# Running sum of squares carried across the two centring steps of the half-0 post-attention layernorm (`less` and `squares` in and under `out_proj`)

A Trainium2 kernel in Tile, reviewed for correctness before it was run.

## The reference

~~~python
import numpy as np
import jax
import jax.numpy as jnp
def _softmax(x, axis=-1):
    return jax.nn.softmax(x, axis=axis)
def _gelu(x):
    return jax.nn.gelu(x, approximate=True)
def _silu(x):
    return jax.nn.silu(x)
def _sigmoid(x):
    return jax.nn.sigmoid(x)
def _layernorm(x, axis=-1, eps=1e-05):
    m = jnp.mean(x, axis=axis, keepdims=True)
    v = jnp.var(x, axis=axis, keepdims=True)
    return (x - m) / jnp.sqrt(v + eps)
def _scatter_add(tgt, idx, src, axis=0):
    return tgt.at[idx].add(src)
def _segment_sum(src, seg, n):
    return jax.ops.segment_sum(src, seg, n)
kernel_name = 'mk_decoder_postln_d1_seqx_r2_8006dd'
def setup_inputs(seed: int=0):
    np.random.seed(seed)
    _w = jnp.asarray
    def _rec_inputs():
        import jax
        import jax.numpy as jnp
        _rk = jax.random.key(seed)
        x = 7.22e-05 + 1 * jax.random.normal(jax.random.fold_in(_rk, 1), (8, 100, 1024), jnp.float32)
        _lenS = 100 - jax.random.randint(jax.random.fold_in(_rk, 7), (8,), 0, max(1, 100 // 4) + 1, jnp.int32)
        _lenS2 = 722 - jax.random.randint(jax.random.fold_in(_rk, 8), (8,), 0, max(1, 722 // 4) + 1, jnp.int32)
        _ctx_2048P = jax.random.normal(jax.random.fold_in(_rk, 11), (8, 16, 1024), jnp.float32)
        _ctx_2048c = jax.random.dirichlet(jax.random.fold_in(_rk, 511), 0.3 * jnp.ones((16,), jnp.float32), (8, 722))
        _ctx_2048t = jnp.einsum('bsk,bkd->bsd', _ctx_2048c, _ctx_2048P)
        _ctx_2048t = _ctx_2048t * jax.lax.rsqrt(jnp.mean(jnp.square(_ctx_2048t)) + 1e-12) * 0.953939
        ctx_2048 = -0.000514642 + 1.00011 * (_ctx_2048t + 0.3 * jax.random.normal(jax.random.fold_in(_rk, 611), (8, 722, 1024), jnp.float32))
        return (x, ctx_2048)
    x, ctx_2048 = _rec_inputs()
    def _L0_attn_setup():
        import jax, jax.numpy as jnp
        import numpy as np
        H = 8
        DK = 128
        DV = 256
        EPS = 1e-05
        ROPE_BASE = 10000.0
        def _rope(x):
            B, T, h, d = x.shape
            inv_freq = 1.0 / ROPE_BASE ** (jnp.arange(0, d, 2, dtype=jnp.float32) / d)
            t = jnp.arange(T, dtype=jnp.float32)
            freqs = t[:, None] * inv_freq[None, :]
            cos = jnp.cos(freqs)[None, :, None, :]
            sin = jnp.sin(freqs)[None, :, None, :]
            x1, x2 = (x[..., :d // 2], x[..., d // 2:])
            return jnp.concatenate([x1 * cos - x2 * sin, x2 * cos + x1 * sin], axis=-1)
        key = jax.random.key(seed)
        ks = jax.random.split(key, 7)
        hidden = 1024
        B, T = (2, 1024)
        w = 0.02
        return {'hidden_states': jax.random.normal(ks[0], (B, T, hidden), jnp.float32), 'Wq': jax.random.normal(ks[1], (hidden, H * DK), jnp.float32) * w, 'Wk': jax.random.normal(ks[2], (hidden, H * DK), jnp.float32) * w, 'Wv': jax.random.normal(ks[3], (hidden, H * DV), jnp.float32) * w, 'Wg': jax.random.normal(ks[4], (hidden, H * DV), jnp.float32) * w, 'Wo': jax.random.normal(ks[5], (H * DV, hidden), jnp.float32) * w, 'g_norm_weight': jnp.ones((DV,), jnp.float32)}
    _L0_attn_all = _L0_attn_setup()
    _L0_attn_in = {k: v for k, v in _L0_attn_all.items() if k in ('Wq', 'Wk', 'Wv', 'Wg', 'Wo', 'g_norm_weight')}
    del _L0_attn_all
    def _L0_xattn_setup():
        import jax, jax.numpy as jnp
        import numpy as np
        HIDDEN = 1024
        NUM_HEADS = 16
        NUM_KV_HEADS = 4
        HEAD_DIM = 128
        ROPE_THETA = 10000.0
        EPS = 1e-06
        def rms_norm(x, w, eps=EPS):
            var = jnp.mean(jnp.square(x), axis=-1, keepdims=True)
            return x * jax.lax.rsqrt(var + eps) * w
        def rope_cache(L, head_dim, theta, dtype):
            inv_freq = 1.0 / theta ** (jnp.arange(0, head_dim, 2, dtype=jnp.float32) / head_dim)
            t = jnp.arange(L, dtype=jnp.float32)
            freqs = jnp.outer(t, inv_freq)
            emb = jnp.concatenate([freqs, freqs], -1)
            cos = jnp.cos(emb).astype(dtype)[None, :, None, :]
            sin = jnp.sin(emb).astype(dtype)[None, :, None, :]
            return (cos, sin)
        def rotate_half(x):
            x1, x2 = jnp.split(x, 2, axis=-1)
            return jnp.concatenate([-x2, x1], axis=-1)
        key = jax.random.key(seed)
        ks = jax.random.split(key, 10)
        B, L, T = (2, 1024, 256)
        q_out = NUM_HEADS * HEAD_DIM
        kv_out = NUM_KV_HEADS * HEAD_DIM
        s = lambda fan_in: 1.0 / np.sqrt(fan_in)
        return {'x': jax.random.normal(ks[0], (B, L, HIDDEN), jnp.float32), 'h_ctx_kv': jax.random.normal(ks[1], (B, T, HIDDEN), jnp.float32), 'wq': jax.random.normal(ks[2], (HIDDEN, q_out), jnp.float32) * s(HIDDEN), 'wk': jax.random.normal(ks[3], (HIDDEN, kv_out), jnp.float32) * s(HIDDEN), 'wv': jax.random.normal(ks[4], (HIDDEN, kv_out), jnp.float32) * s(HIDDEN), 'wo': jax.random.normal(ks[5], (q_out, HIDDEN), jnp.float32) * s(q_out), 'wk_ctx': jax.random.normal(ks[6], (HIDDEN, kv_out), jnp.float32) * s(HIDDEN), 'wv_ctx': jax.random.normal(ks[7], (HIDDEN, kv_out), jnp.float32) * s(HIDDEN), 'q_norm_w': jnp.ones((HEAD_DIM,), jnp.float32), 'k_norm_w': jnp.ones((HEAD_DIM,), jnp.float32)}
    _L0_xattn_all = _L0_xattn_setup()
    _L0_xattn_in = {k: v for k, v in _L0_xattn_all.items() if k in ('wq', 'wk', 'wv', 'wo', 'wk_ctx', 'wv_ctx', 'q_norm_w', 'k_norm_w')}
    del _L0_xattn_all
    def _L0_ffn_setup():
        import jax, jax.numpy as jnp
        import numpy as np
        DIM_IN = 1024
        DIM_HIDDEN = 4096
        key = jax.random.key(seed)
        k_x, k_g, k_u, k_d = jax.random.split(key, 4)
        s_in = 1.0 / np.sqrt(DIM_IN)
        s_hid = 1.0 / np.sqrt(DIM_HIDDEN)
        x = jax.random.normal(k_x, (4, 1024, DIM_IN), dtype=jnp.float32)
        w_gate = jax.random.uniform(k_g, (DIM_HIDDEN, DIM_IN), jnp.float32, -s_in, s_in)
        w_up = jax.random.uniform(k_u, (DIM_HIDDEN, DIM_IN), jnp.float32, -s_in, s_in)
        w_down = jax.random.uniform(k_d, (DIM_IN, DIM_HIDDEN), jnp.float32, -s_hid, s_hid)
        return {'x': x, 'w_gate': w_gate, 'w_up': w_up, 'w_down': w_down}
    _L0_ffn_all = _L0_ffn_setup()
    _L0_ffn_in = {k: v for k, v in _L0_ffn_all.items() if k in ('w_gate', 'w_up', 'w_down')}
    del _L0_ffn_all
    return {'x': x, 'ctx_2048': ctx_2048, 'L0_attn_Wq': _L0_attn_in['Wq'], 'L0_attn_Wk': _L0_attn_in['Wk'], 'L0_attn_Wv': _L0_attn_in['Wv'], 'L0_attn_Wg': _L0_attn_in['Wg'], 'L0_attn_Wo': _L0_attn_in['Wo'], 'L0_attn_g_norm_weight': _L0_attn_in['g_norm_weight'], 'L0_xattn_wq': _L0_xattn_in['wq'], 'L0_xattn_wk': _L0_xattn_in['wk'], 'L0_xattn_wv': _L0_xattn_in['wv'], 'L0_xattn_wo': _L0_xattn_in['wo'], 'L0_xattn_wk_ctx': _L0_xattn_in['wk_ctx'], 'L0_xattn_wv_ctx': _L0_xattn_in['wv_ctx'], 'L0_xattn_q_norm_w': _L0_xattn_in['q_norm_w'], 'L0_xattn_k_norm_w': _L0_xattn_in['k_norm_w'], 'L0_ffn_w_gate': _L0_ffn_in['w_gate'], 'L0_ffn_w_up': _L0_ffn_in['w_up'], 'L0_ffn_w_down': _L0_ffn_in['w_down']}
def reference(x, ctx_2048, L0_attn_Wq, L0_attn_Wk, L0_attn_Wv, L0_attn_Wg, L0_attn_Wo, L0_attn_g_norm_weight, L0_xattn_wq, L0_xattn_wk, L0_xattn_wv, L0_xattn_wo, L0_xattn_wk_ctx, L0_xattn_wv_ctx, L0_xattn_q_norm_w, L0_xattn_k_norm_w, L0_ffn_w_gate, L0_ffn_w_up, L0_ffn_w_down):
    import jax
    import jax.numpy as jnp
    def _L0_attn_ref(hidden_states, Wq, Wk, Wv, Wg, Wo, g_norm_weight):
        import jax, jax.numpy as jnp
        import numpy as np
        H = 8
        DK = 128
        DV = 256
        EPS = 1e-05
        ROPE_BASE = 10000.0
        def _rope(x):
            B, T, h, d = x.shape
            inv_freq = 1.0 / ROPE_BASE ** (jnp.arange(0, d, 2, dtype=jnp.float32) / d)
            t = jnp.arange(T, dtype=jnp.float32)
            freqs = t[:, None] * inv_freq[None, :]
            cos = jnp.cos(freqs)[None, :, None, :]
            sin = jnp.sin(freqs)[None, :, None, :]
            x1, x2 = (x[..., :d // 2], x[..., d // 2:])
            return jnp.concatenate([x1 * cos - x2 * sin, x2 * cos + x1 * sin], axis=-1)
        B, T, _ = hidden_states.shape
        q = (hidden_states @ Wq).reshape(B, T, H, DK)
        k = (hidden_states @ Wk).reshape(B, T, H, DK)
        v = (hidden_states @ Wv).reshape(B, T, H, DV)
        g = (hidden_states @ Wg).reshape(B, T, H, DV)
        q = _rope(q)
        k = _rope(k)
        gamma = 1.0 - jnp.exp2(-5.0 - jnp.arange(H, dtype=jnp.float32))
        idx = jnp.arange(T)
        diff = idx[:, None] - idx[None, :]
        causal = diff >= 0
        log2g = jnp.log2(gamma)[:, None, None]
        D = jnp.where(causal[None], jnp.exp2(log2g * jnp.where(causal, diff, 0)[None]), 0.0)
        scale = DK ** (-0.5)
        scores = jnp.einsum('bihd,bjhd->bhij', q * scale, k) * D[None]
        o = jnp.einsum('bhij,bjhd->bihd', scores, v)
        rms = jax.lax.rsqrt(jnp.mean(o * o, axis=-1, keepdims=True) + EPS)
        o = o * rms * g_norm_weight
        o = o * (g * jax.nn.sigmoid(g))
        return o.reshape(B, T, H * DV) @ Wo
    def _L0_xattn_ref(x, h_ctx_kv, wq, wk, wv, wo, wk_ctx, wv_ctx, q_norm_w, k_norm_w):
        import jax, jax.numpy as jnp
        import numpy as np
        HIDDEN = 1024
        NUM_HEADS = 16
        NUM_KV_HEADS = 4
        HEAD_DIM = 128
        ROPE_THETA = 10000.0
        EPS = 1e-06
        def rms_norm(x, w, eps=EPS):
            var = jnp.mean(jnp.square(x), axis=-1, keepdims=True)
            return x * jax.lax.rsqrt(var + eps) * w
        def rope_cache(L, head_dim, theta, dtype):
            inv_freq = 1.0 / theta ** (jnp.arange(0, head_dim, 2, dtype=jnp.float32) / head_dim)
            t = jnp.arange(L, dtype=jnp.float32)
            freqs = jnp.outer(t, inv_freq)
            emb = jnp.concatenate([freqs, freqs], -1)
            cos = jnp.cos(emb).astype(dtype)[None, :, None, :]
            sin = jnp.sin(emb).astype(dtype)[None, :, None, :]
            return (cos, sin)
        def rotate_half(x):
            x1, x2 = jnp.split(x, 2, axis=-1)
            return jnp.concatenate([-x2, x1], axis=-1)
        B, L, _ = x.shape
        T = h_ctx_kv.shape[1]
        rep = NUM_HEADS // NUM_KV_HEADS
        q = (x @ wq).reshape(B, L, NUM_HEADS, HEAD_DIM)
        k = (x @ wk).reshape(B, L, NUM_KV_HEADS, HEAD_DIM)
        v = (x @ wv).reshape(B, L, NUM_KV_HEADS, HEAD_DIM)
        q = rms_norm(q, q_norm_w)
        k = rms_norm(k, k_norm_w)
        k_ctx = (h_ctx_kv @ wk_ctx).reshape(B, T, NUM_KV_HEADS, HEAD_DIM)
        v_ctx = (h_ctx_kv @ wv_ctx).reshape(B, T, NUM_KV_HEADS, HEAD_DIM)
        k_ctx = rms_norm(k_ctx, k_norm_w)
        cos, sin = rope_cache(L, HEAD_DIM, ROPE_THETA, x.dtype)
        q = q * cos + rotate_half(q) * sin
        k = k * cos + rotate_half(k) * sin
        k_full = jnp.concatenate([k_ctx, k], axis=1)
        v_full = jnp.concatenate([v_ctx, v], axis=1)
        k_full = jnp.repeat(k_full, rep, axis=2)
        v_full = jnpp_repeat = jnp.repeat(v_full, rep, axis=2)
        i = jnp.arange(L)[:, None]
        j = jnp.arange(L)[None, :]
        causal = jnp.where(j > i, -jnp.inf, 0.0).astype(x.dtype)
        mask = jnp.concatenate([jnp.zeros((L, T), x.dtype), causal], axis=1)
        scale = 1.0 / np.sqrt(HEAD_DIM)
        scores = jnp.einsum('blhd,bmhd->bhlm', q, k_full) * scale + mask
        probs = jax.nn.softmax(scores, axis=-1)
        out = jnp.einsum('bhlm,bmhd->blhd', probs, v_full)
        out = out.reshape(B, L, NUM_HEADS * HEAD_DIM)
        return out @ wo
    def _L0_ffn_ref(x, w_gate, w_up, w_down):
        import jax, jax.numpy as jnp
        import numpy as np
        DIM_IN = 1024
        DIM_HIDDEN = 4096
        gate = jnp.einsum('bsd,hd->bsh', x, w_gate)
        up = jnp.einsum('bsd,hd->bsh', x, w_up)
        gated = jax.nn.silu(gate) * up
        return jnp.einsum('bsh,dh->bsd', gated, w_down)
    x = _layernorm(x + _L0_attn_ref(x, L0_attn_Wq, L0_attn_Wk, L0_attn_Wv, L0_attn_Wg, L0_attn_Wo, L0_attn_g_norm_weight), axis=-1)
    x = _layernorm(x + _L0_xattn_ref(x, ctx_2048, L0_xattn_wq, L0_xattn_wk, L0_xattn_wv, L0_xattn_wo, L0_xattn_wk_ctx, L0_xattn_wv_ctx, L0_xattn_q_norm_w, L0_xattn_k_norm_w), axis=-1)
    x = _layernorm(x + _L0_ffn_ref(x, L0_ffn_w_gate, L0_ffn_w_up, L0_ffn_w_down), axis=-1)
    return x
_drawn_inputs = setup_inputs
def setup_inputs(seed=0):
    import zlib
    import numpy as np
    out = dict(_drawn_inputs(seed))
    spreads = {'L0_attn_g_norm_weight': (1.0, 0.2),
     'L0_xattn_q_norm_w': (1.0, 0.2),
     'L0_xattn_k_norm_w': (1.0, 0.2)}
    factors = {}
    for name, (base, spread) in spreads.items():
        noise = np.random.default_rng([zlib.crc32(name.encode()), seed]).standard_normal(out[name].shape)
        drawn = base * np.exp(spread * noise) if base else spread * noise
        out[name] = jnp.asarray(drawn.astype(out[name].dtype))
    for name, factor in factors.items():
        out[name] = (out[name] * factor).astype(out[name].dtype)
    return out
~~~

## The kernel before

This version deadlocked:

~~~text
DeadlockException: Deadlock detected!
Tile s2_5042 (needed by I-5043, InstTensorTensor from kernel.py::262) is waiting for a slot of tag 's2' (without tag= or offset=, a tile's tag is its name) of pool 'ln1' (bufs=2); all of that tag's slots are held by s2_4965, s2_5038.
Tile w_5492 (needed by I-5494, InstTensorCopy from kernel.py::54) is waiting for a slot of tag 'w' (without tag= or offset=, a tile's tag is its name) of pool 'wp' (bufs=4); all of that tag's slots are held by w_5159, w_5231, w_5391, w_5457.
Tile wst_5593 (needed by I-5595, InstDMACopy from kernel.py::59) is waiting for a slot of tag 'wst' (without tag= or offset=, a tile's tag is its name) of pool 'wp' (bufs=3); all of that tag's slots are held by wst_5491, wst_5583, wst_5588.
If the tiles on a line above must be live at the same time, raise bufs= for their tag or give some of them another tag.
  line 1008, in kernel: with tile.TileContext(nc, schedule_with_timeline_sim=True) as tc:
~~~

Parts that the change does not touch are left out, as marked.

~~~python
import math
import concourse.bass as bass
import concourse.tile as tile
from concourse import bass_isa, mybir
from concourse.masks import make_identity
from concourse._compat import with_exitstack
F32 = mybir.dt.float32
FR = mybir.dt.float32r
AF = mybir.ActivationFunctionType
ALU = mybir.AluOpType
PSUM = bass.MemoryType.PSUM
DRAM = bass.MemoryType.DRAM
RED = bass_isa.ReduceOp
P = 128
B, T, D = 8, 100, 1024
NB = 4
N = NB * T
KT = D // P
QT = KT // 2
SC, SH = 722, 362
SN = [SH, SC - SH]
NC = 7
ORDER = (6, 5, 0, 1, 2, 3, 4)
# ... lines 24 to 28 left out
NKV = 4
NHID = 32
UNITS = NHID // 2
NEG = -1.0e30
WARM = 16
LN_EXP = "natural_log_exp_and_others"
@with_exitstack
def decoder_layer(ctx, tc, xT, cT, w1, wo1, w2, wo2, wc, w3, wd, gw, qw, kw, trig, dec, mask, out):
    nc = tc.nc
    def sbuf(name, bufs, side=None):
        return tc.tile_pool(name=name, bufs=bufs, side=side, reuse_waits="tile")
    cp = ctx.enter_context(sbuf("const", 1))
    wp = ctx.enter_context(sbuf("wp", 1))
    dr = ctx.enter_context(tc.tile_pool(name="dr", bufs=1, space=DRAM))
    ps = ctx.enter_context(tc.tile_pool(name="ps", bufs=1, space=PSUM))
    banks = {"a": 3, "s": 4, "v": 1}
    def bank(tag):
        return ps.tile([P, 512], F32, tag=tag, name=tag, bufs=banks[tag])
    def f32(ap):
        return ap.bitcast(F32)
    def bt(ap):
        return ap.rearrange("p (b t) -> p b t", b=NB)
    def split(dst, src):
        return split2(dst[:, 0], dst[:, 1], src)
    def split2(hi, lo, src):
        return nc.scalar.copy(hi, src), nc.vector.tensor_tensor(lo, src, f32(hi), ALU.subtract)
    def load_w(src, w=None, pinned=None):
        st = wp.tile([P, KT * P], F32, tag="wst", name="wst", bufs=3)
        if w is None:
            w = wp.tile([P, 2, KT * P], FR, tag="w", name="w", bufs=4)
        nc.sync.dma_start(out=st, in_=src)
        if pinned:
            with tc.issue_after(pinned[0].ins), tc.issue_after(pinned[1].ins):
                split(w, st)
        else:
            split(w, st)
        return w
    def load_ws(i):
        w = wp.tile([P, 2, KT * P], FR, tag="w", name="w", bufs=4)
        nc.sync.dma_start(out=f32(w), in_=f32(wcd[i]))
        return w
    pin = tc.keep_in_program_order
    def mm3(acc, lh, ll, rh, rl, start, stop, chain=False, pinned=False):
        i = nc.tensor.matmul(acc, lh, rh, start=start, stop=False, skip_group_check=chain)
        if pinned:
            pin(i)
        nc.tensor.matmul(acc, lh, rl, start=False, stop=False, skip_group_check=chain)
        nc.tensor.matmul(acc, ll, rh, start=False, stop=stop, skip_group_check=chain)
    def mmw(acc, w, k, rh, rl, start, stop, pinned=False):
        c = slice(k * P, (k + 1) * P)
        mm3(acc, w[:, 0, c], w[:, 1, c], rh, rl, start, stop, pinned=pinned)
    turn = [0]
    def acc_tag():
        turn[0] += 1
        return "as"[turn[0] % 2]
    def between(todo, k):
        if todo and k in todo:
            todo[k]()
            return True
        return False
    def proj(w, z, n=N, tag="a", todo=None):
        acc = bank(tag)[:, :n]
        for k in range(KT):
            pinned = between(todo, k)
            t = z[k // QT]
            mmw(acc, w, k, t[:, 0, k % QT, :n], t[:, 1, k % QT, :n], k == 0, k == KT - 1, pinned)
        return acc
    def ln_exp():
        tc.keep_in_program_order(nc.scalar.preload_act_table_set(LN_EXP))
    def inv_root(pool, ss, eps, n=N, pin=False, at=None):
        r = pool.tile([P, n], F32, tag="r0", name="r0") if at is None else at
        ln = nc.scalar.activation(r, ss, AF.Ln, bias=eps)
        if pin:
            tc.keep_in_program_order(ln)
        nc.scalar.activation(r, r, AF.Exp, scale=-0.5)
        q = pool.tile([P, n], F32, tag="r1", name="r1")
        nc.scalar.activation(q, r, AF.Square)
        nc.vector.scalar_tensor_tensor(q, ss, eps, q, ALU.add, ALU.mult)
        out = q if at is None else at
        nc.vector.scalar_tensor_tensor(out, q, 3.0, r, ALU.subtract, ALU.mult)
        return out
    def all_red(pool, x, tag, op=RED.add):
        y = pool.tile([P, N], F32, tag=tag, name=tag)
        nc.gpsimd.partition_all_reduce(y, x, P, op)
        return y
    def rope(pool, acc, cosw, sinw, tag="t1", op=ALU.add, swapped=None):
        t1 = pool.tile([P, N], F32, tag=tag, name=tag)
        t2 = pool.tile([P, N], F32, tag="t2", name="t2") if swapped is None else swapped
        h = P // 2
        nc.scalar.copy(t2[0:h], acc[h:P])
        nc.scalar.copy(t2[h:P], acc[0:h])
        nc.vector.tensor_tensor(bt(t1), bt(acc), cosw[:, None, :].to_broadcast([P, NB, T]), ALU.mult)
        nc.vector.tensor_tensor(bt(t2), bt(t2), sinw[:, None, :].to_broadcast([P, NB, T]), ALU.mult)
        nc.vector.tensor_tensor(t1, t1, t2, op)
        return t1
    def tokens_first(pool, acc, copied=True):
        vt = acc
        if copied:
            vt = pool.tile([P, N], F32, tag="vt", name="vt", bufs=1)
            nc.scalar.copy(vt, acc)
        tr = bank("s")
        for b in range(NB):
            nc.tensor.transpose(tr[0:T, b * P:(b + 1) * P], vt[:, b * T:(b + 1) * T], ident)
        return tr[0:T]
    o1d = dr.tile([NH1, P, 2, 2, 2, N], FR, name="o1d")
    qd = dr.tile([NKV, 4, P, B, 2, T], FR, name="qd")
    kd = dr.tile([NKV, P, B, 2, T], FR, name="kd")
    vd = dr.tile([NKV, T, B, 2, P], FR, name="vd")
    o2d = dr.tile([B, P, NKV, 4, 2, T], FR, name="o2d")
    zd = dr.tile([2, P, KT, N], F32, name="zd")
    zd2 = dr.tile([2, P, KT, N], F32, name="zd2")
    wcd = dr.tile([2 * NKV, P, 2, KT * P], FR, name="wcd")
    hd = dr.tile([QT - 1, 7, P, 2, QT, N], FR, name="hd")
    h3d = dr.tile([4, P, 2, QT, N], FR, name="h3d")
    bp = ctx.enter_context(sbuf("big", 2 * KT // QT))
    def big(shape):
        return bp.tile(shape, FR, tag="big", name="big")
    ident = cp.tile([P, P], F32, name="ident")
    make_identity(nc, ident)
    onem = cp.tile([P, P], F32, name="onem")
    nc.vector.memset(onem, 1.0 / D)
    onem7 = cp.tile([P, P], F32, name="onem7")
    nc.vector.memset(onem7, 1.0 / (D - P))
    warm = bank("v")
    for _ in range(WARM):
        nc.tensor.matmul(warm[:, 0:P], onem, onem, start=True, stop=True)
    def const(v, name):
        t = cp.tile([P, 1], F32, name=name)
        nc.vector.memset(t, v)
        return t
    eps_ln = const(1e-5, "eps_ln")
    eps_o = const(256e-5, "eps_o")
    eps_k = const(128e-6, "eps_k")
    rks = []
    for i in range(2):
        rk = cp.tile([P, 6], F32, name=f"rk{i}")
        nc.vector.memset(rk, 1.0)
        rks.append(rk)
    msk = cp.tile([P, 2, T], F32, name="msk")
    wts = cp.tile([P, 4], F32, name="wts")
    gws = cp.tile([P, 2], F32, name="gws")
    kws = cp.tile([P, 1], F32, name="kws")
    tq = cp.tile([P, 2, T], F32, name="tq")
    tk = cp.tile([P, 2, T], F32, name="tk")
    def load_constants(p, trg):
        dcy = p.tile([T, NH1, T], F32, name="dcy", bufs=1)
        nc.sync.dma_start(out=dcy, in_=dec)
        nc.sync.dma_start(out=msk, in_=mask)
        nc.sync.dma_start(out=wts[:, 0:2], in_=gw)
        nc.sync.dma_start(out=wts[:, 2:3], in_=qw)
        nc.sync.dma_start(out=wts[:, 3:4], in_=kw)
        nc.vector.tensor_scalar(gws, wts[:, 0:2], -8.0, None, ALU.mult)
        nc.vector.tensor_scalar(kws, wts[:, 3:4], -0.5 * math.sqrt(P), None, ALU.mult)
        nc.vector.tensor_scalar(tq, trg[:, 2:4], wts[:, 2:3], None, ALU.mult)
        nc.vector.tensor_scalar(tk, trg[:, 2:4], wts[:, 3:4], None, ALU.mult)
        for t in (tq, tk):
            sw = p.tile([P, T], F32, tag="vt", name="sw", bufs=1)
            nc.vector.tensor_copy(sw, t[:, 1])
            nc.vector.tensor_copy(t[0:P // 2, 1], sw[P // 2:P])
            nc.vector.tensor_copy(t[P // 2:P, 1], sw[0:P // 2])
        return dcy
    def out_proj(half, w, load_o, res, yp, ybufs, p, make_z, dst, z, steps={}):
        og = load_o(half)
        y = None
        s1 = p.tile([P, N], F32, tag="s1", name="s1", bufs=2)
        early = {}
        first = 4 if half == 0 else 1
        for ms in [range(first)] + [[m] for m in range(first, KT)]:
            accs = [bank(("aaasaaaa", "sssaaass")[half][m])[:, :N] for m in ms]
            todo = steps.get(ms[0])
            if half == 1 and KT - 1 in ms:
                todo = {QT: lambda: early.update(norm_early(y, s1, p))}
            for c in range(2):
                for m, acc in zip(ms, accs):
                    wt = load_w(w[m, c])
                    for k in range(KT):
                        kt = c * KT + k
                        pinned = between(todo, k) if c == 0 and m == ms[0] else False
                        rh, rl = og(kt)
                        a = acc if len(rh.shape) == 2 else bt(acc)
                        mmw(a, wt, k, rh, rl, kt == 0, kt == 2 * KT - 1, pinned)
            if y is None:
                y = yp.tile([P, KT, N], F32, tag="y", name="y", bufs=ybufs)
            for m, acc in zip(ms, accs):
                rs = yp.tile([P, N], F32, tag="rs", name="rs", bufs=2)
                nc.sync.dma_start(out=rs, in_=res[half, :, m])
                if early:
                    nc.vector.tensor_tensor(rs, rs, early["mean"], ALU.subtract)
                    with tc.high_priority():
                        nc.vector.tensor_tensor(y[:, m], acc, rs, ALU.add)
                else:
                    nc.vector.tensor_tensor(y[:, m], acc, rs, ALU.add)
                    add_up(s1, y, m)
        kept = {}
        def centre():
            kept["mean"] = bank("s")[:, :N]
            pin(nc.tensor.matmul(kept["mean"], onem, s1, start=True, stop=True))
        def less(ms):
            for m in ms:
                nc.vector.tensor_tensor(y[:, m], y[:, m], kept["mean"], ALU.subtract)
            sq = squares(y, p, ms)
            if "sq" in kept:
                nc.vector.tensor_tensor(sq, sq, kept["sq"], ALU.add)
            kept["sq"] = sq
        def whole():
            var = bank("v")[:, :N]
            pin(nc.tensor.matmul(var, onem, kept["sq"], start=True, stop=True))
            z.append(make_z(half))
            scaled(y, inv_root(p, var, eps_ln), lambda m: dst[half, :, m], z[half])
        def late():
            norm_late(y, early, p)
            z.append(make_z(half))
            scaled(y, inv_root(p, early["vs"], eps_ln), lambda m: dst[half, :, m], z[half])
        if half == 0:
            return {0: {QT: centre}, 1: {QT: lambda: less(range(QT))}, 2: {QT: lambda: less(range(QT, KT))},
                    4: {QT: whole}}, y
        sq = squares(y, p, [KT - 1])
        return {QT: lambda: summed(early["delta"], y[:, KT - 1], True, True),
                KT - 1: lambda: (summed(early["var"], early["sq"], True), summed(early["var"], sq, False, True), late())}, y
    def summed(acc, x, start=False, stop=False):
        pin(nc.tensor.matmul(acc, onem, x, start=start, stop=stop, skip_group_check=True))
    def add_up(s1, y, m):
        if m > 0:
            nc.vector.tensor_tensor(s1, y[:, 0] if m == 1 else s1, y[:, m], ALU.add)
    def squares(y, p, ms):
        s2 = None
        for m in ms:
            sq = p.tile([P, y.shape[2]], F32, tag="sq", name="sq", bufs=2)
            nc.scalar.activation(sq, y[:, m], AF.Square)
            if s2 is None:
                s2 = sq
            else:
                s3 = p.tile([P, y.shape[2]], F32, tag="s2", name="s2", bufs=2)
                nc.vector.tensor_tensor(s3, s2, sq, ALU.add)
                s2 = s3
        return s2
    def scaled(y, r, dst, z=None):
        for m in range(KT):
            nc.vector.scalar_tensor_tensor(y[:, m], y[:, m], -0.5, r, ALU.mult, ALU.mult)
            if z is not None:
                split(z[m // QT][:, :, m % QT], y[:, m])
            nc.sync.dma_start(out=dst(m), in_=y[:, m])
    def norm_root(y, s1, p):
        n = y.shape[2]
        mean = bank("s")[:, :n]
        pin(nc.tensor.matmul(mean, onem, s1, start=True, stop=True))
        for m in range(KT):
            nc.vector.tensor_tensor(y[:, m], y[:, m], mean, ALU.subtract)
        var = bank("v")[:, :n]
        nc.tensor.matmul(var, onem, squares(y, p, range(KT)), start=True, stop=True)
        vs = p.tile([P, n], F32, tag="vs", name="vs")
        nc.scalar.copy(vs, var)
        return inv_root(p, vs, eps_ln, n)
    def norm_early(y, s1, p):
        first = KT - 1
        mean, delta, var = bank("s")[:, :N], bank("s")[:, :N], bank("v")[:, :N]
        pin(nc.tensor.matmul(mean, onem7, s1, start=True, stop=True))
        for m in range(first):
            nc.vector.tensor_tensor(y[:, m], y[:, m], mean, ALU.subtract)
        return {"mean": mean, "delta": delta, "var": var, "sq": squares(y, p, range(first))}
    def norm_late(y, e, p):
        def less(ms):
            for m in ms:
                pin(nc.vector.tensor_tensor(y[:, m], y[:, m], e["delta"], ALU.subtract))
        e["vs"] = p.tile([P, N], F32, tag="vs", name="vs")
        nc.scalar.activation(e["vs"], e["delta"], AF.Square)
        less(range(QT))
        pin(nc.vector.tensor_tensor(e["vs"], e["var"], e["vs"], ALU.subtract))
        less(range(QT, KT))
    H = QT * P
    def load_raw(src):
        st = wp.tile([P, KT * P], F32, tag="wst", name="wst", bufs=3)
        if isinstance(src, list):
            for i, s in enumerate(src):
                nc.sync.dma_start(out=st[:, i * H:(i + 1) * H].rearrange("p (u c) -> p u c", u=QT), in_=s)
        else:
            nc.sync.dma_start(out=st, in_=src)
        return st
    def w_split(src, w=None):
        if w is None:
            w = wp.tile([P, 2, KT * P], FR, tag="w", name="w", bufs=4)
        split(w, src)
        return w
    def seven(pool, src0, src1, zb, tags, temp=None, got=None, into=None):
        r0, r1 = load_raw(src0), load_raw(src1)
        a11, a12, a21, a22 = r0[:, :H], r0[:, H:], r1[:, :H], r1[:, H:]
        x, y, z = (bank(t)[:, :N] for t in tags)
        def prod(acc, wt, b, start=True, stop=True):
            t, c = wt
            for k in range(QT):
                e = slice(c * H + k * P, c * H + (k + 1) * P)
                mm3(acc, t[:, 0, e], t[:, 1, e], zb[b][:, 0, k], zb[b][:, 1, k],
                    start and k == 0, stop and k == QT - 1, True)
        def first(acc, name):
            with tc.high_priority():
                if into is not None:
                    nc.vector.tensor_tensor(into[name], acc, into[name], ALU.add)
                    return None
                t = temp()
                nc.scalar.copy(t, acc)
            return t
        def rest(t, acc, name):
            with tc.high_priority():
                t = t if into is None else into[name]
                nc.vector.tensor_tensor(t, acc, t, ALU.add)
            if got is not None:
                got(name, t)
        ta = w_split(r0)
        v = pool.tile([P, 2 * H], F32, tag="ws", name="ws", bufs=1)
        nc.vector.tensor_tensor(v[:, :H], a21, a22, ALU.add)
        nc.vector.tensor_tensor(a21, a11, a21, ALU.subtract)
        nc.vector.tensor_tensor(a11, v[:, :H], a11, ALU.subtract)
        nc.vector.tensor_tensor(v[:, H:], a12, a11, ALU.subtract)
        yield
        prod(x, (ta, 0), "b11")
        p1 = first(x, "c11")
        td = pool.tile([P, 2, H], FR, tag="wd", name="wd", bufs=1)
        split(td, a11)
        yield
        prod(z, (ta, 1), "b21")
        rest(p1, z, "c11")
        tb = w_split(r1)
        yield
        prod(x, (td, 0), "t2", start=False)
        u2 = first(x, "c21")
        yield
        prod(y, (tb, 0), "t3")
        p7 = first(y, "c22")
        tv = w_split(v)
        yield
        prod(x, (tv, 0), "t1", start=False)
        rest(p7, x, "c22")
        yield
        prod(y, (tb, 1), "t4", start=False)
        rest(u2, y, "c21")
        yield
        prod(x, (tv, 1), "b22", start=False)
        if into is not None:
            rest(None, x, "c12")
        else:
            got("c12", x)
    def in_turn(units):
        at = sorted((7 * i + 2 * j, i) for i in range(len(units)) for j in range(-1, 7))
        started = {}
        for _, i in at:
            make, then = units[i]
            if i not in started:
                started[i] = make()
            try:
                next(started[i])
            except StopIteration:
                then()
    with sbuf("l1", 2) as p:
        def temp():
            return p.tile([P, N], F32, tag="tp", name="tp", bufs=10)
        zb = {}
        for half in range(2):
            for j in (1, 2):
                zb["b%d%d" % (j, half + 1)] = big([P, 2, QT, N])
            if half == 0:
                st = wp.tile([P, KT * P], F32, tag="wst", name="wst", bufs=3)
                w0 = wp.tile([P, 2, KT * P], FR, tag="w", name="w", bufs=4)
                for i in range(QT):
                    c = slice(2 * i * P, 2 * (i + 1) * P)
                    nc.scalar.dma_start(out=st[:, c], in_=w1[0, 0][:, c])
            for k in range(KT):
                xs = temp()
                if half == 0 and k % 2 == 0:
                    c = slice(k * P, (k + 2) * P)
                    split(w0[:, :, c], st[:, c])
                nc.sync.dma_start(out=xs, in_=xT[half, :, k])
                at = split(zb["b%d%d" % (k // QT + 1, half + 1)][:, :, k % QT], xs)
                if half == 1 and k == 5:
                    wk0 = load_w(w1[0, 1], pinned=at)
                    trg = p.tile([P, 4, T], F32, name="trg", bufs=1)
                    nc.sync.dma_start(out=trg, in_=trig)
        x = [[zb["b11"], zb["b21"]], [zb["b12"], zb["b22"]]]
        dcy = load_constants(p, trg)
        def mixed(k):
            if k == 0:
                for name in ("t1", "t2", "t3"):
                    zb[name] = p.tile([P, 2, QT, N], FR, tag="zt", name=name, bufs=3)
            r = {}
            for name, half, kk in (("b11", 0, k), ("b12", 1, k), ("b21", 0, QT + k), ("b22", 1, QT + k)):
                r[name] = temp()
                nc.sync.dma_start(out=r[name], in_=xT[half, :, kk])
            r["t3"] = temp()
            for name, dst, a, b in (("t3", "t3", "b22", "b12"), ("t1", "b12", "b12", "b11"),
                                    ("t2", "b22", "b22", "b12"), ("t4", "b21", "b21", "b22")):
                nc.vector.tensor_tensor(r[dst], r[a], r[b], ALU.subtract)
                if name == "t4":
                    r4.append(r[dst])
                else:
                    split(zb[name][:, :, k], r[dst])
        r4 = []
        HB = ((0, 0), (1, 1), (0, 1), (1, 0))
        qk, v, oo, ss = {}, {}, {}, {}
        def of_qk(half, i, acc):
            qk[half, i] = rope(p, acc, trg[:, 2 * i], trg[:, 2 * i + 1], f"qk{i}", ALU.subtract)
        def of_v(half, blk, acc, copied):
            tr = tokens_first(p, acc, copied)
            v[half, blk] = p.tile([T, NB * P], F32, tag=f"v{blk}", name="vv")
            nc.scalar.copy(v[half, blk], tr)
        def core(h):
            for half in range(2):
                q, k = qk[half, 0], qk[half, 1]
                pf = p.tile([T, NB, T], F32, tag="pf", name="pf")
                s = bt(bank("v")[0:T, :N])
                for b in range(NB):
                    e = slice(b * T, (b + 1) * T)
                    nc.tensor.matmul(s[:, b], k[:, e], q[:, e], start=True, stop=True)
                nc.vector.tensor_tensor(pf, s, dcy[:, h, None, :].to_broadcast([T, NB, T]), ALU.mult)
                ot = p.tile([P, 2, N], F32, tag="ot", name="ot")
                sq = p.tile([P, 2, N], F32, tag="sq", name="sq", bufs=1)
                for blk in range(2):
                    vv = v[half, blk]
                    o = bank("s")[:, :N]
                    for b in range(NB):
                        nc.tensor.matmul(bt(o)[:, b], vv[:, b * P:(b + 1) * P], pf[:, b], start=True, stop=True)
                    nc.scalar.activation(ot[:, blk], o, AF.Copy, scale=gws[:, blk:blk + 1])
                    nc.scalar.activation(sq[:, blk], o, AF.Square)
                nc.vector.tensor_tensor(sq[:, 0], sq[:, 0], sq[:, 1], ALU.add)
                oo[half], ss[half] = ot, all_red(p, sq[:, 0], "ss")
            w = wp.tile([P, 2, KT * P], FR, tag="w", name="w", bufs=4)
            st = load_raw(wc[h])
            nc.scalar.copy(w[:, 0], st)
            nc.scalar.activation(w[:, 1], f32(w[:, 0]), AF.Copy, scale=-1.0)
            nc.sync.dma_start(out=f32(wcd[h]), in_=f32(w))
            nc.gpsimd.dma_start(out=f32(wcd[h])[:, 1], in_=st, accum_op=ALU.add)
        def gated(h, g):
            ln_exp()
            rs = [inv_root(p, ss[half], eps_o, pin=True) for half in range(2)]
            for half, r in enumerate(rs):
# ... lines 462 to 465 left out
                of = p.tile([P, 2, N], FR, tag="of", name="of", bufs=1)
# ... lines 467 to 489 left out
        C = ("c11", "c22", "c21", "c12")
# ... lines 491 to 511 left out
    with sbuf("ln1", 1) as p:
        z1, todo = [], {}
        for half in range(2):
            todo, _ = out_proj(half, wo1, load_o1, xT, p, 2, p, lambda _: [
                z1p.tile([P, 2, QT, N], FR, tag="z", name="z") for _ in range(2)], zd, z1, todo)
# ... lines 517 to 521 left out
    def load_context(b):
        cz.clear()
        for hf in range(2):
            n = SN[hf]
            z = [big([P, 2, QT, SH]) for _ in range(2)]
            for k in range(0, KT, 2):
                cs = wp.tile([P, KT * P], F32, tag="wst", name="cs", bufs=3)
# ... lines 529 to 532 left out
    def context_keys(kv):
        kall = ka.tile([P, 2, SC + T], FR, tag="kall", name="kall")
        wk = load_ws(2 * kv)
        sq = ka.tile([P, SC], F32, tag="ksq", name="ksq", bufs=1)
        ss = ka.tile([P, 6 * P], F32, tag="kss", name="kss", bufs=1)
        row = dr.tile([6, P], F32, tag="row", name="row", bufs=2)
        nc.gpsimd.memset(ss[:, SC:], 1.0)
        def step(hf):
            n, at = SN[hf], slice(hf * SH, hf * SH + SN[hf])
            acc = proj(wk, cz[hf], n)
            nc.scalar.activation(sq[:, at], acc, AF.Square)
            nc.gpsimd.partition_all_reduce(ss[:, at], sq[:, at], P, RED.add)
            nc.scalar.activation(kall[:, 0, at], acc, AF.Copy, scale=kws)
            nc.vector.scalar_tensor_tensor(kall[:, 1, at], acc, kws, f32(kall[:, 0, at]), ALU.mult, ALU.subtract)
# ... lines 547 to 549 left out
    def context_values(kv):
        wv = load_ws(2 * kv + 1)
        vt = ka.tile([P, SC], F32, bufs=1, tag="cvt", name="cvt")
# ... lines 553 to 557 left out
    with sbuf("l2", 2) as p:
        for kv in range(NKV):
            for i0, i1 in ((0, 4), (4, 6)) if kv == 0 else ((0, 2), (2, 4), (4, 6)):
# ... lines 561 to 563 left out
                if (kv, i0) in ((1, 2), (2, 2)):
                    step, kept = context_keys(kv - 1)
                    early.append(kept)
                if (kv, i0) in ((1, 2), (2, 0), (2, 2), (3, 0)):
                    step(i0 == 0)
                for half in range(2):
                    bs = slice(half * NB, (half + 1) * NB)
                    for i in range(i0, i1):
                        acc = acc2.pop() if acc2 else proj(ws[i - i0], z1[half])
                        if i == 5:
                            tr = tokens_first(p, acc).rearrange("p (b d) -> p b d", b=NB)
                            vs = p.tile([T, NB, 2, P], FR, tag="vs", name="vs", bufs=1)
# ... lines 576 to 578 left out
                        sq = p.tile([P, N], F32, tag="sq", name="sq")
                        nc.scalar.activation(sq, acc, AF.Square)
                        ss = all_red(p, sq, "ss")
                        tb = tq if i < 4 else tk
                        t = rope(p, acc, tb[:, 0], tb[:, 1], swapped=bank("s")[:, :N])
# ... lines 584 to 586 left out
                        d = p.tile([P, NB, 2, T], FR, tag="d", name="d", bufs=3)
# ... lines 588 to 592 left out
    with sbuf("cx", 2) as p, sbuf("c1", 1) as p1:
        ph = p1.tile([P, NC, N], FR, name="ph")
        pl = p1.tile([P, NC, N], FR, name="pl")
        valls = [p1.tile([P, NC, 2, P], FR, name=f"vall{i}") for i in range(2)]
        for t in [ph[:, 0], pl[:, 0]] + [v[:, 6] for v in valls]:
            nc.gpsimd.memset(f32(t), 0.0)
        for b in range(B):
            if b > 0:
                load_context(b)
            for kv in range(NKV):
# ... lines 603 to 612 left out
                q = p.tile([P, 4, 2, T], FR, tag="q", name="q")
# ... lines 614 to 622 left out
                rr = p.tile([P, 6], F32, tag="rr", name="rr")
                with nc.allow_non_contiguous_dma("a row turned into a column"):
                    nc.sync.dma_start(out=rr, in_=row.rearrange("c p -> p c"))
                r0 = p.tile([P, 6], F32, tag="rr0", name="rr0")
                nc.scalar.activation(r0, rr, AF.Ln, bias=eps_k)
                nc.scalar.activation(r0, r0, AF.Exp, scale=-0.5)
                r1 = p.tile([P, 6], F32, tag="rr1", name="rr1")
                nc.vector.tensor_tensor(r1, r0, r0, ALU.mult)
                nc.vector.scalar_tensor_tensor(r1, rr, eps_k, r1, ALU.add, ALU.mult)
                rk = rks[kv % 2]
                nc.vector.scalar_tensor_tensor(rk[:, 0:5], r1[:, 0:5], 3.0, r0[:, 0:5], ALU.subtract, ALU.mult)
                nc.vector.scalar_tensor_tensor(rk[0:C5, 5:6], r1[0:C5, 5:6], 3.0, r0[0:C5, 5:6], ALU.subtract, ALU.mult)
                s = p1.tile([P, NC, N], F32, tag="s", name="s")
                mx = p.tile([P, N], F32, tag="mx", name="mx")
# ... lines 637 to 639 left out
                for j, c in enumerate(ORDER):
# ... lines 641 to 645 left out
                    if c >= 5:
                        nc.vector.scalar_tensor_tensor(
                            bt(sc), bt(sp), rk[:, 5:6] if c == 5 else 1.0,
                            msk[0:rows, c - 5, None, t0:].to_broadcast([rows, 4, T - t0]), ALU.mult, ALU.add)
                    else:
                        nc.scalar.activation(sc, sp, AF.Copy, scale=rk[:, c:c + 1])
# ... lines 652 to 656 left out
                sm = p.tile([P, N], F32, tag="mx", name="sm")
                for j0, j1 in ((0, 1), (1, 3), (3, 5), (5, 7)):
# ... lines 659 to 668 left out
                    for j in range(max(j0, 2), j1):
                        nc.vector.tensor_tensor(sm, s[:, 1] if j == 2 else sm, s[:, j], ALU.add)
                    if j0 == 1:
                        s6 = part(sm, 6)
                        nc.vector.tensor_tensor(s6, s6, bt(s[0:R6, 0, :N6]), ALU.add)
                sb = all_red(p, sm, "mb")
                ov = bank("v")[:, :N]
# ... lines 676 to 681 left out
                r = p.tile([P, N], F32, bufs=1, tag="r0", name="r0")
# ... lines 683 to 686 left out
                of = p.tile([P, N], F32, bufs=1, tag="ofs", name="ofs")
                nc.vector.scalar_tensor_tensor(of, ov, -1.0, r, ALU.mult, ALU.mult)
                oh = p.tile([P, 4, 2, T], FR, bufs=1, tag="oh", name="oh")
# ... lines 690 to 702 left out
    def z_tile():
        return z2p.tile([P, 2, QT, N], FR, tag="z", name="z", bufs=3)
    def f_tile():
        return fp.tile([P, 2, QT, N], FR, tag="f", name="f")
# ... lines 707 to 709 left out
    def mixed2(y):
        for name in ("t1", "t2", "t3", "t4"):
            zb[name] = big([P, 2, QT, N])
        def put(name, j, a, b):
            t = y2p.tile([P, N], F32, tag="mix", name="mix", bufs=3)
# ... lines 715 to 717 left out
        for j in range(QT):
            r = []
            for k in (j, QT + j):
                r.append(y2p.tile([P, N], F32, tag="rs", name="rs", bufs=2))
# ... lines 722 to 735 left out
    def temp():
        return sp.tile([P, N], F32, tag="s", name="s", bufs=10)
    C = ("c11", "c12", "c21", "c22")
# ... lines 739 to 752 left out
    def gated_block(u, name, acc):
        if u not in hid:
            hid[u] = ff.tile([P, 4, N], F32, tag="r", name="r")
# ... lines 756 to 759 left out
        else:
            nc.vector.tensor_tensor(at, acc, gates[u, name], ALU.mult)
        done[u] = done.get(u, 0) + 1
        if done[u] == 4:
            combine(u, r)
    done = {}
    def combine(u, r):
        h = ff.tile([P, 7, N], FR, tag="h", name="h")
# ... lines 768 to 773 left out
        t = ff.tile([P, 4, N], F32, tag="t", name="t")
# ... lines 775 to 796 left out
    def after_up(u):
# ... lines 798 to 801 left out
        elif u == UNITS - 1:
# ... lines 803 to 807 left out
            hk_slots.append(lambda: hk.tile([P, 2, QT, N], FR, tag="h", name="h", bufs=2))
# ... lines 809 to 822 left out
    def load_y(pool):
        for _ in range(2):
            m = 2 * len(y2)
            y2.append(pool.tile([P, 2, 2 * N], F32, tag="y", name="y", bufs=2))
# ... lines 827 to 842 left out
    def down_unit(q, m):
        def loads():
            if q < QT - 2:
                parts = {2: down_order[0:2], 4: down_order[2:4]}
                load_chunk(q + 1, parts.get(m, ()))
            elif m in (2, 4):
                load_last(m // 4)
# ... lines 850 to 867 left out
    def norm_last(y, s1, p, dst):
# ... lines 869 to 877 left out
        def add_block(i):
            m = first + i
            f = (KT - 1) / first
            pin(nc.vector.scalar_tensor_tensor(y[:, m], mean, -f, y[:, m], ALU.mult, ALU.add))
            pin(nc.vector.tensor_tensor(y[:, m], y[:, m], accs[i], ALU.add))
            q = p.tile([P, N], F32, tag="s2", name="s2", bufs=2)
            nc.scalar.activation(q, y[:, m], AF.Square)
# ... lines 885 to 890 left out
        for i in range(first // 2):
            nc.vector.scalar_tensor_tensor(pair(i), wide(mean), -f, pair(i), ALU.mult, ALU.add)
            sqs.append(p.tile([P, 2, N], F32, tag="sw", name="sw", bufs=3))
            nc.scalar.activation(sqs[-1], pair(i), AF.Square)
        pin(nc.vector.tensor_tensor(sqs[0], sqs[0], sqs[1], ALU.add))
        q6 = add_block(0)
        pin(nc.vector.tensor_tensor(sqs[0], sqs[0], sqs[2], ALU.add))
        prods(1, range(KT))
        q7 = add_block(1)
        pin(nc.vector.tensor_tensor(sqs[1][:, 0], sqs[0][:, 0], sqs[0][:, 1], ALU.add))
        summed(delta, y[:, KT - 2], start=True)
        summed(var, q6, start=True)
# ... lines 903 to 907 left out
        vs = p.tile([P, N], F32, tag="vs", name="vs")
# ... lines 909 to 922 left out
    with sbuf("ln3", 1, "right") as lnp:
        ws, todo = [], {}
        for half in range(2):
            y = rows(half)
            s1 = lnp.tile([P, N], F32, tag="s1", name="s1", bufs=2)
            for m in range(KT if half == 0 else KT - 2):
# ... lines 929 to 933 left out
                acc = proj(ws[m], z3[half], tag=acc_tag(), todo=todo.pop(m, None))
                nc.vector.tensor_tensor(y[:, m], y[:, m], acc, ALU.add)
                add_up(s1, y, m)
            dst = lambda m, half=half: out[:, m, half * N:(half + 1) * N]
            if half == 0:
                kept = {}
                def centred(y=y, s1=s1):
                    mean = bank("s")[:, :N]
                    pin(nc.tensor.matmul(mean, onem, s1, start=True, stop=True))
                    for m in range(KT):
                        nc.vector.tensor_tensor(y[:, m], y[:, m], mean, ALU.subtract)
                    kept["sq"] = squares(y, lnp, range(KT))
                def whole(y=y, dst=dst):
                    var = bank("v")[:, :N]
                    pin(nc.tensor.matmul(var, onem, kept["sq"], start=True, stop=True))
                    scaled(y, inv_root(lnp, var, eps_ln), dst)
                todo = {0: {QT: centred}, QT: {0: whole}}
        norm_last(y, s1, lnp, dst)
def _chunks(w, n):
    import numpy as np
    K, M = w.shape
# ... lines 955 to 975 left out
def kernel(**inputs):
# ... lines 977 to 1002 left out
    for name, arr in ins.items():
        arr = np.ascontiguousarray(arr)
        arrays["in_" + name] = arr
        args.append(nc.dram_tensor("in_" + name, arr.shape, mybir.dt.from_np(arr.dtype), kind="ExternalInput").ap())
    args.append(nc.dram_tensor("out_y", (P, KT, 2 * N), F32, kind="ExternalOutput").ap())
# ... lines 1008 to 1013 left out
~~~

## The change

The half-0 layernorm after each use of `out_proj` is spread over the matmul stream of half 1: a mean, two centring steps of four row blocks each, then the variance and scaling. The change lets `squares` start from an existing partial sum. The second centring step then continues the first step's chain, where it used to build its own chain and join the two at the end. This is meant to keep at most two `s2` tiles alive at any time, matching `bufs=2`.

~~~diff
--- before.py
+++ after.py
@@ -225,12 +225,9 @@
             pin(nc.tensor.matmul(kept["mean"], onem, s1, start=True, stop=True))
         def less(ms):
             for m in ms:
                 nc.vector.tensor_tensor(y[:, m], y[:, m], kept["mean"], ALU.subtract)
-            sq = squares(y, p, ms)
-            if "sq" in kept:
-                nc.vector.tensor_tensor(sq, sq, kept["sq"], ALU.add)
-            kept["sq"] = sq
+            kept["sq"] = squares(y, p, ms, kept.get("sq"))
         def whole():
             var = bank("v")[:, :N]
             pin(nc.tensor.matmul(var, onem, kept["sq"], start=True, stop=True))
             z.append(make_z(half))
@@ -249,10 +246,9 @@
         pin(nc.tensor.matmul(acc, onem, x, start=start, stop=stop, skip_group_check=True))
     def add_up(s1, y, m):
         if m > 0:
             nc.vector.tensor_tensor(s1, y[:, 0] if m == 1 else s1, y[:, m], ALU.add)
-    def squares(y, p, ms):
-        s2 = None
+    def squares(y, p, ms, s2=None):
         for m in ms:
             sq = p.tile([P, y.shape[2]], F32, tag="sq", name="sq", bufs=2)
             nc.scalar.activation(sq, y[:, m], AF.Square)
             if s2 is None:
~~~

## The check

The check is the build for the chip, then a run in the instruction-level simulator with its race detector on. The run must end, and the outputs must be finite and agree with the reference within bounds. The ways it can end:

A. it passes
B. a data race: two accesses to the same memory (SBUF, PSUM or DRAM) that nothing orders, a PSUM bank conflict among them
C. a semaphore race: a wait that different increments can meet, or an increment or clear that is not ordered with a wait and can change what the wait sees
D. deadlock or hang: instructions wait on each other for ever, whether the build finds the cycle, the simulator stops, or the run times out
E. NaN or inf turns up in an output or on the way
F. wrong values: finite, but they differ from the reference by more than the check allows
G. a read of memory that was never written or still holds another tile's data, or an access out of bounds
H. the build refuses the kernel: no space, an operand or instruction that the hardware rules do not allow, or a check of the builder such as low-precision accumulation
I. the chip stops the program with an error

## The review, before the run

**Slots of tag `s2` in pool `ln1` (bufs=2).** This is the riskiest place, since the earlier build stopped here.

- Old code: the first `less(range(QT))` left its total in `kept["sq"]`, which held one slot. The second call started from nothing, so its first `s3` took the other slot. Its second `s3` needed a third slot while both were live. That matches the message: `s2_5042` waits on `s2_4965` and `s2_5038`.
- New code, first call: the first square becomes `s2`, then three `s3` tiles a, b, c follow. Each reads only its predecessor and a `sq`.
- New code, second call: it enters with `s2 = c`, and four tiles d, e, f, g follow. d = c + sq4 holds c and d, then c is dead and e takes its slot. The peak is two.
- g lives until the matmul in `whole`, at m=4 of half 1. `norm_early` at m=7 then makes six more. Its first fits beside g, and its second needs g released. The matmul reading g is pinned earlier in program order and depends on nothing from m=7, so there is no cycle.
- `early["sq"]` then holds one slot. The trailing `squares(y, p, [KT - 1])` makes only a `sq` tile.

**Slots of tag `sq` (bufs=2).** When the chain starts from nothing, two squares are live until the first add. When it continues, one is enough. The last half-1 square waits alone for `summed(early["var"], sq, False, True)`. Safe.

**The `w` and `wst` lines of the message.** Spacing of the tile numbers suggests that the held `w` tiles are those of m=4 and m=7. Those are the blocks whose later matmuls are pinned behind `whole` and `norm_early`. Both wait on the `s2` chain, so these lines are consequences. Nothing in the load path needs more than 4 and 3 slots once the pinned matmuls advance.

**PSUM tag `s` (4 banks).** Half 1 writes acc0, the mean from `centre`, acc1 and acc2. That makes four, once half 0's acc3 has been drained into `y`. The mean is released after the second `less`, which now completes. Later acc6, acc7, the early mean and `delta` also come to four. Safe.

**PSUM tag `v` (1 bank).** `var` in `whole` is last read in `inv_root`. The `var` of `norm_early` is first written by `summed` in the step that ends with `late()`, after that. Safe.

**Control flow.** `kept` is a fresh dictionary for each `out_proj` call. `kept.get("sq")` gives `None` at step 1 and tile c at step 2. Steps {0, 1, 2, 4} match half 1's single-block groups, because `first` is 1 there. Each runs once, guarded by `c == 0 and m == ms[0]`. The three-argument callers (the trailing call in `out_proj`, `norm_root`, `norm_early`, `centred` in `ln3`) keep the default `None` and their old behaviour.

**Values.** `kept["sq"]` after step 2 is the sum of all eight squared, centred blocks. `onem` holds 1/D, so `var` is the biased variance that the reference uses. Only fp32 summation order changes. In `scaled`, the -0.5 cancels the sign and factor of `inv_root`'s Newton step, as before.

**Ordering and reads.** Squares read `y[:, m]` after its subtraction and before the in-place scaling in `scaled`. These are accesses to tracked tiles, so semaphores are generated. Every `s3` is fully written before it is read, with shape [P, N] throughout. The changed adds have both operands in SBUF. The centring subtraction has one PSUM input, inside the limit of one that the Trainium skill's "PSUM — Partial Sum Buffer" states.

**Space.** No tag or buffer count grows.

**Least trust.** The part of the schedule after this point deserves the least trust, because the earlier build never got past it. In particular, the pinned `late` work runs inside the first projection after the `out_proj` loop. `z1[0]` is appended by `whole` before that projection can read it. `delta`, `var` and `vs` each have a slot there. No second cycle shows in the visible code.

Chances: A 0.88, B 0.01, C 0.01, D 0.05, E 0.01, F 0.02, G 0.01, H 0.01, I 0.00.

Forecast: A.

## The result

The version passed the check. It also gave the right result on a Trainium2 chip.

## Why

**What failed before.** The build named `s2_5042`, waiting on `s2_4965` and `s2_5038`. The numbers fit the two centring steps of half 1, if each tile and each instruction takes one number.

- Suppose `s2_4965` is the last `s3` of `less(range(QT))` and its add is 4966.
- The rest of block 1 follows: 12 matmuls, 5 items of `load_w`, 24 matmuls, and 4 items that evict the block.
- Block 2 then begins: 1 bank, 5 items of `load_w` and 12 matmuls.
- The second `less` adds 4 subtractions and two pairs of `sq` tile and activation. That is 71 items, ending at 5037.
- `s2_5038` is therefore the first `s3` of the second step. After its add and one more `sq` pair, `s2_5042` is the second, written by I-5043.

In code order the two holders come first, then the waiter, then the release. `s2_4965` was to be released by the old join `nc.vector.tensor_tensor(sq, sq, kept["sq"], ALU.add)`, which stood after the whole second chain. `s2_5038` is released by the waiter's own add. So the waiter needed a slot that only its own add, or later code dependent on it, could free.

**What holds now.** `kept["sq"] = squares(y, p, ms, kept.get("sq"))` hands the first total to the second chain as its starting `s2`. The first new add reads that total, and afterwards nothing else does. Each `s3` has only its predecessor alive beside it, so the peak is two against `bufs=2`.

**The next user of the tag.** `norm_early` builds six more `s3` tiles at block 7. Its first fits beside the final total of `whole`. Its second needs that total released by `pin(nc.tensor.matmul(var, onem, kept["sq"], start=True, stop=True))`. That matmul stands earlier, at block 4, and needs nothing from block 7.

**The other two lines of the message.** Counting on in the same way puts `w_5159` and `w_5231` in block 4, and `w_5391` and `w_5457` in block 7. `w_5492` is the first weight after the loop. The first matmuls of blocks 4 and 7 after their steps are pinned behind `whole` and `norm_early`, which need the `s2` chain. The change touched neither `w` nor `wst`, and the build then went through. Both lines were therefore consequences.

**The numbers.** `kept` is new in each call of `out_proj`, so the first step starts from `None`. After the second step the total covers all eight blocks, and `onem` divides by D. Only the order of the fp32 additions differs.

**Slips that would break it (not run).**

- With `s2` at `bufs=1`, an `s3` could not be written while its predecessor was still to be read, and the build would deadlock.
- Without the `kept.get("sq")` argument, the variance would cover blocks 4 to 7 only. The output would be finite and wrong.
- A reader of the first total placed after the second add of the new chain and dependent on it would bring back the third live tile.

**Not settled.** The runs give no schedule, so how closely the `s2`, `s` and `v` slots are used in time is not shown. The numbering match is strong but rests on `og` creating nothing when called. Uses of `out_proj` in lines left out are not covered by this count.

## On a chip

For this version the chip run gave the right result, so nothing in the changed sums is left open for that run. In general the accuracy of table-driven functions is a matter for the chip: the Trainium skill's "ScalarE: Activation LUTs" measures `Exp` off by up to 165 ULP on inputs in [1,2), and `inv_root` refines its `Ln`/`Exp` result with one further step in code. How closely the simulator follows those tables is not shown.

## The review in hindsight

The forecast was right. The deciding step was the count of live `s2` tiles, with "d = c + sq4 holds c and d, then c is dead and e takes its slot" against the old second chain that "needed a third slot while both were live". The numbers in the message, counted through the loop, agree with that reading.

The step on `norm_early` also mattered: it placed the pinned matmul that releases the last total before the tiles that need the slot.

One part rested on less than it could have. The held `w` tiles were assigned to blocks 4 and 7 from "Spacing of the tile numbers suggests". An exact count from `s2_5042` through the loop body gives the same blocks and would have made it firm. The conclusion does not change.

## What to carry to other kernels

When a partial result is kept across calls of a helper that rotates tiles of one tag, count the kept tile as a held slot through every trip of the next call, up to the instruction that last reads it. If that reader stands after the chain and depends on it, the chain has one slot less. Starting the chain from the kept value lets the first trip release it without raising `bufs`, provided that nothing later reads it. In a deadlock message with several lines, look for the wait whose release stands later in the code than the waiter; here the weight-tile lines went away once that one was cured.
